# A change to a kernel

A Trainium2 kernel in raw Bass. Each change is traced through the code before it is run; then its result is given, and at the end why.

## The inputs

From the reference program:

~~~python
kernel_name = 'mk_lm_tower_d1_tok_ids768_r4_34b917'
~~~

The reference program's inputs, by name, type and shape:

~~~text
x: int32 [8, 1024]
L0_tok_tok_table: float32 [50257, 192]
L0_tok_pos_table: float32 [16, 192]
L0_tok_carry_W: float32 [192, 192]
L0_attn_conv_w: float32 [12, 3, 16, 4]
L0_attn_conv_b: float32 [12, 3, 16]
L0_attn_mem_Wq: float32 [4, 16, 16]
L0_attn_mem_Wk: float32 [4, 16, 16]
L0_attn_mem_Wv: float32 [4, 128, 16]
L0_attn_mem_Wg_w: float32 [4, 1, 16]
L0_attn_mem_Wg_b: float32 [4, 1]
L0_attn_mem_Wout: float32 [4, 16, 128]
L0_attn_gate_w: float32 [384, 192]
L0_attn_router_w: float32 [12, 192]
L0_attn_router_b: float32 [12]
L0_attn_mixg_w: float32 [192, 192]
L0_attn_mixg_b: float32 [192]
L0_attn_mix_w: float32 [192, 192]
L0_attn_mix_b: float32 [192]
L0_ffn_in_weight: float32 [768, 192]
L0_ffn_in_bias: float32 [768]
L0_ffn_out_weight: float32 [768, 192]
~~~

## The kernel

This version passes the check below. Parts that the changes do not touch are left out, as marked.

~~~python
from contextlib import ExitStack
import concourse.bass as bass
from concourse import mybir
F32 = mybir.dt.float32
F32R = mybir.dt.float32r
I32 = mybir.dt.int32
U32 = mybir.dt.uint32
ALU = mybir.AluOpType
ACT = mybir.ActivationFunctionType
P = 128
C = 192
C2 = C - P
B, T = 8, 1024
HALF = 512
NG = B * T // HALF
NJ = HALF // P
HD = 16
NH = 12
HID = 768
NC = HID // P
CH = 64
EPS = 1e-5
TAPS = 4
DILATIONS = [(1, 2, 4), (1, 1, 1), (4, 8, 16), (8, 16, 32), (32, 64, 128), (64, 128, 64),
             (64, 128, 256), (1, 100, 200), (1, 125, 250), (1, 256, 512), (3, 9, 27), (5, 25, 125)]
MEM_HEADS = (6, 7, 8, 9)
ORDER = [h for h in range(NH) if h not in MEM_HEADS] + list(MEM_HEADS)
FIRST_MEM = NH - len(MEM_HEADS)
NM = len(MEM_HEADS)
TRI = 3
NT = NH // TRI
DIGIT_AT = 32
DIGIT_ROWS = 2 * DIGIT_AT + HD
GW = 2 * C + NH
def history(place, stage):
    return min(HALF, (TAPS - 1) * DILATIONS[ORDER[place]][stage])
def tap_range(half, shift):
    lo = HALF + shift if half == 0 else max(HALF, shift)
    return (lo, 2 * HALF), (lo - shift, 2 * HALF - shift)
def lm_tower(nc, x, tok, posT, pos_tab, carryT, conv, memq, memk, memv, memo, memg, membg,
             gateT, router_b, mixgT, mixg_b, mixT, mix_b, finT, fin_b, fout, digits, ident, mask, out):
    with ExitStack() as ctx:
        def sb(name, shape, dt=F32):
            return ctx.enter_context(nc.sbuf_tensor(name, shape, dt))
        def sem(name):
            return ctx.enter_context(nc.semaphore(name))
        def scratch(name, shape):
            return nc.dram_tensor(name, shape, F32, kind="Internal").ap()
        bank = [ctx.enter_context(nc.psum_tensor(f"bank{i}", [P, 512], F32)) for i in range(8)]
# ... lines 50 to 126 left out
        S = {n: sem(n) for n in names}
# ... lines 128 to 135 left out
            spans[name] = (raw1[:, at1:at1 + n1], raw2[:, at2:at2 + n2])
            at1, at2 = at1 + n1, at2 + n2
        assert at1 <= TRI * 2 * HALF and at2 <= TRI * 2 * HALF
        WEIGHTS = {"gate": ((spans["gate"][0], gate_h[:, :], gate_l[:, :]), (spans["gate"][1], gate2_h[:, :], gate2_l[:, :])),
                   "mixg": ((spans["mixg"][0], mixg_h[:, :], mixg_l[:, :]), (spans["mixg"][1], mixg2_h[:, :], mixg2_l[:, :])),
                   "mix": ((spans["mix"][0], mix_h[:, :], mix_l[:, :]), (spans["mix"][1], mix2_h[:, :], mix2_l[:, :])),
                   "fin": ((spans["fin"][0], fin_h[:, :], fin_l[:, :]), (spans["fin"][1], fin2_h[:, :], fin2_l[:, :])),
                   "fout": ((spans["fout"][0], fout_h[:, :, :].rearrange("p k c -> p (k c)"),
                             fout_l[:, :, :].rearrange("p k c -> p (k c)")),)}
        cols, at = {}, 0
        for name, n in (("carry1", C), ("carry2", C), ("posT1", HD), ("posT2", HD), ("qT1", HD), ("qT2", HD),
                        ("memk", C2), ("memq", C2), ("memv", C2), ("memo", C2), ("memg", 1), ("tabs", C)):
            cols[name] = slice(at, at + n)
            at += n
        digit_sb = heads[0:DIGIT_ROWS, :, :].rearrange("p a b -> p (a b)")[:, 0:T]
        taps_at, init_at, hy_at = {}, {}, {}
        n_taps = n_init = n_hy = 0
        for half in range(2):
            for t in range(NT):
# ... lines 155 to 176 left out
        def before(half, t):
            n = half * NT + t - 1
            return None if n < 0 else (n // NT, n % NT)
        def view(ap, name, rows=P):
            return ap[0:rows, cols[name]]
        def bank_jc(i):
            return bank[i][:, 0:2 * C].rearrange("p (j c) -> p j c", j=2)
        def bank_g(i):
            return bank[i][:, 0:4 * (C2 + 1)].rearrange("p (c n) -> p c n", c=4)
        block = ctx.enter_context(nc.Block())
        @block.sync
        def _(sp):
# ... lines 189 to 195 left out
            for name, src in (("gate", gateT), ("mixg", mixgT), ("mix", mixT), ("fin", finT)):
                first, second = spans[name]
                sp.dma_start(first, src[0:P, :]).then_inc(S[f"ld_{name}"], 16)
                sp.dma_start(second[0:C2, :], src[P:C, :]).then_inc(S[f"ld_{name}"], 16)
                sp.dma_start(second[C2:P, :], src[P:C, :]).then_inc(S[f"ld_{name}"], 16)
            sp.dma_start(spans["fout"][0].rearrange("p (k c) -> p k c", k=NC),
                         fout.rearrange("(k p) c -> p k c", p=P)).then_inc(S["ld_fout"], 16)
            for dst, src in ((mixg_bh[:, :], mixg_b[0:P, :]), (mixg_bh2[:, :], mixg_b[P:C, :]),
                             (mix_b_sb[:, :], mix_b.partition_broadcast(P)), (fin_b_sb[:, :], fin_b)):
# ... lines 205 to 207 left out
            def store_h(g, p):
                sp.wait_ge(S["h_ready"], g + 1)
                sp.dma_start(h_dram[g], res[:, p, :, :].rearrange("p j c -> p (j c)")).then_inc(h_stored[p], 16)
            def store_x(g, p, b, half):
                span = slice(half * HALF, (half + 1) * HALF)
                sp.wait_ge(S["x_ready"], 2 * (g + 1))
                sp.dma_start(x_dram[b, 0:P, span], big1[:, p, :]).then_inc(x_stored[p], 16)
                sp.dma_start(x_dram[b, P:C, span], big2[0:C2, p, :]).then_inc(x_stored[p], 16)
                sp.wait_ge(S["hw_half"], g + 1)
                sp.dma_start(hw_dram[:, b, span], hw_row[:, p, :]).then_inc(x_stored[p], 16)
            def store_y(g, p, b, half):
                sp.wait_ge(S["y_ready"], g + 1)
                sp.dma_start(y_dram[b, :, half * HALF:(half + 1) * HALF], y_sb[:, p, :]).then_inc(y_stored[p], 16)
            def load_x0(half, t):
                prev = before(half, t)
                for p in range(2):
                    sp.wait_ge(x_stored[p], 48 * 4 * (half + 1))
                if prev:
                    sp.wait_ge(S["taps_done"], taps_at[(*prev, 0)])
                for s in range(TRI):
                    place = t * TRI + s
                    lo = HALF if half == 0 else HALF - history(place, 0)
                    at = lo - HALF * (1 - half)
                    sp.dma_start(win[0][:, s, lo:2 * HALF],
                                 x_dram[:, place * HD:(place + 1) * HD, at:HALF * (half + 1)]).then_inc(S["x0_loaded"], 16)
# ... lines 233 to 247 left out
            def save_tail(half, t, stage):
                sp.wait_ge(S["taps_done"], taps_at[half, t, stage])
                for s in range(TRI):
                    place = t * TRI + s
                    n = history(place, stage + 1)
                    sp.dma_start(tail_dram[stage][place, :, HALF - n:HALF],
                                 win[stage + 1][:, s, 2 * HALF - n:2 * HALF]).then_inc(tail_saved[stage], 16)
            def load_tail(t, stage):
                prev = before(1, t)
                sp.wait_ge(tail_saved[stage], 16 * NH)
                sp.wait_ge(S["taps_done"], taps_at[(*prev, stage + 1)])
                for s in range(TRI):
                    place = t * TRI + s
                    n = history(place, stage + 1)
                    sp.dma_start(win[stage + 1][:, s, HALF - n:HALF],
                                 tail_dram[stage][place, :, HALF - n:HALF]).then_inc(tail_loaded[stage], 16)
            def store_heads(half, t):
                sp.wait_ge(S["taps_done"], taps_at[half, t, 2])
                for s in range(TRI):
                    place = t * TRI + s
                    sp.dma_start(o_dram[:, place * HD:(place + 1) * HD, half * HALF:(half + 1) * HALF],
                                 heads[:, s, :]).then_inc(S["o_stored"], 16)
            def after_unit(half, t, stage):
                more = t + 1 < NT
                if stage < 2 and half == 0:
                    save_tail(half, t, stage)
                if stage == 0 and more:
                    load_x0(half, t + 1)
                if stage == 1 and half == 1 and more:
                    load_tail(t + 1, 0)
                if stage == 2:
                    store_heads(half, t)
                    if more:
                        load_hy(half, t + 1)
                        if half == 1:
                            load_tail(t + 1, 1)
            def after_units(g, slots):
                for slot in slots:
                    for part in parts_in(g, slot):
                        if is_last(*part):
                            after_unit(*part[:3])
            def load_group(g, p, b, half):
                if not isinstance(g, int) or g >= 2:
                    sp.wait_ge(S["q_ready"], 2 * (g - 1))
                    sp.wait_ge(S["o_lo_ready"], 2 * (g - 1))
                    sp.wait_ge(S["h2_ready"], g - 1)
                span = slice(half * HALF, (half + 1) * HALF)
                sp.dma_start(big1[:, p, :], o_dram[b, 0:P, span]).then_inc(o_loaded[p], 16)
                sp.dma_start(big2[0:C2, p, :], o_dram[b, P:C, span]).then_inc(o_loaded[p], 16)
                sp.dma_start(res[:, p, :, :].rearrange("p j c -> p (j c)"), h_dram[g]).then_inc(r_loaded[p], 16)
            def store_out(g, p, b, half):
                sp.wait_ge(S["out_ready"], g + 1)
                sp.dma_start(out[b, half * HALF:(half + 1) * HALF, :].rearrange("(j p) c -> p j c", p=P),
                             h2[:, p, :, :]).then_inc(out_stored[p], 16)
            store_h(0, 0)
            store_h(1, 1)
            for g in (0, 1):
                store_x(g, g % 2, g, 0)
                store_h(g + 2, g % 2)
            with sp.Fori(1, 4) as i:
                for k in range(2):
                    g = 2 * i + k
                    store_x(g, k, g, 0)
                    store_y(g - 2, k, g - 2, 0)
                    store_h(g + 2, k)
            load_x0(0, 0)
            for g in range(B, NG):
                store_x(g, g % 2, g - B, 1)
                store_y(g - 2, g % 2, (g - 2) % B, (g - 2) // B)
                if g + 2 < NG:
                    store_h(g + 2, g % 2)
                if g == B:
                    load_hy(0, 0)
                after_units(g, range(4))
            for g in (NG - 2, NG - 1):
# ... lines 323 to 327 left out
            sp.wait_ge(S["o_stored"], 16 * NH)
            for p in range(2):
                sp.wait_ge(h_stored[p], 16 * NG // 2)
            load_group(0, 0, 0, 0)
            load_group(1, 1, 1, 0)
            for part in PARTS[1][:LEAD]:
                if is_last(*part):
                    after_unit(*part[:3])
            for g in range(B):
                after_units(NG + g, range(3))
                if g == B - 2:
                    sp.wait_ge(S["o_stored"], 2 * 16 * NH)
                load_group(g + 2, g % 2, (g + 2) % B, (g + 2) // B)
                after_units(NG + g, range(3, NC))
                store_out(g, g % 2, g, 0)
            with sp.Fori(B // 2, NG // 2 - 1) as i:
                for k in range(2):
                    g = 2 * i + k
                    load_group(g + 2, k, g + 2 - B, 1)
                    store_out(g, k, g - B, 1)
            for g in (NG - 2, NG - 1):
                store_out(g, g % 2, g - B, 1)
            for p in range(2):
                sp.wait_ge(out_stored[p], 16 * NG // 2)
        @block.gpsimd
        def _(pool):
            nc.gpsimd.memset(half_neg[:, :], -0.5).then_inc(S["pool_consts"], 1)
            def gather(g):
                p = g % 2
                if g >= 2:
                    pool.wait_ge(S["n_ready"], g - 1)
                    pool.wait_ge(h_stored[p], 16 * (g // 2))
                half, b = g // B, g % B
                for j in range(NJ):
                    row = (b * T + half * HALF) // P + j
                    nc.gpsimd.indirect_dma_start(
                        out=res[:, p, j, :], out_offset=None, in_=tok,
                        in_offset=bass.IndirectOffsetOnAxis(ap=idx[:, row:row + 1], axis=0)).then_inc(gathered[p], 16)
            def power(k, p):
                pool.wait_ge(S["var_ready"], k + 1)
                nc.gpsimd.tensor_tensor(rstd[:, p, :], var[:, p, :], half_neg[:, :], ALU.pow).then_inc(S["rstd_ready"], 1)
            pool.wait_ge(S["idx_ready"], 1)
            gather(0)
            gather(1)
            pool.wait_ge(S["pool_consts"], 1)
            power(0, 0)
            gather(2)
            def masks(g):
                if g == 0:
                    pool.wait_ge(S["ld_mem"], 16 * 7)
                pool.wait_ge(S["step_done"], 8 * g + 7)
                if g:
                    pool.wait_ge(S["y_mm"], g)
                first = zero_st[:, :] if g < B else st_mid[:, g - B, :]
                nc.gpsimd.tensor_tensor(st_bd[:, 0, :], first, mask_sb[:, :], ALU.mult).then_inc(S["masked"], 1)
                nc.gpsimd.tensor_tensor(st_bd[:, 1:8, :], st[:, :, :],
                                        mask_sb[:, :].rearrange("p (o c) -> p o c", o=1).to_broadcast((C2, 7, C2)),
                                        ALU.mult).then_inc(S["masked"], 1)
            def low_weights():
                n = 2
                for name in ("mixg", "mix", "fin", "fout"):
                    for raw, high, low in WEIGHTS[name]:
                        n += 1
                        pool.wait_ge(S["w_hi"], n)
                        nc.gpsimd.tensor_tensor(low, raw, high.bitcast(F32), ALU.subtract).then_inc(S["weights_ready"], 1)
            for g in range(NG):
                if g + 1 < NG:
                    power(g + 1, (g + 1) % 2)
                if g >= 2:
                    masks(g - 2)
                if g + 3 < NG:
                    gather(g + 3)
                if g == 1:
                    low_weights()
            masks(NG - 2)
            masks(NG - 1)
            def low_parts(g, p):
                pool.wait_ge(S["o_hi_ready"], 2 * g + 1)
                nc.gpsimd.tensor_tensor(o_lo[:, :], big1[:, p, :], o_hi[:, :].bitcast(F32), ALU.subtract).then_inc(S["o_lo_ready"], 1)
                pool.wait_ge(S["o_hi_ready"], 2 * g + 2)
                pool.wait_ge(S["o_lo_ready"], 2 * g + 1)
                nc.gpsimd.tensor_tensor(o_2[C2:P, :], big2[0:C2, p, :], o_2[0:C2, :].bitcast(F32), ALU.subtract).then_inc(S["o_lo_ready"], 1)
                pool.wait_ge(r_loaded[p], 16 * (g // 2 + 1) if isinstance(g, int) else 8 * (g - p) + 16)
                pool.wait_ge(S["o_lo_ready"], 2 * g + 2)
                nc.gpsimd.tensor_tensor(res[:, p, :, :], res[:, p, :, :],
                                        mix_b_sb[:, :].rearrange("p (o c) -> p o c", o=1).to_broadcast((P, NJ, C)),
                                        ALU.add).then_inc(S["res_biased"], 1)
                pool.wait_ge(S["q_hi_ready"], 2 * g + 1)
                nc.gpsimd.tensor_tensor(q_lo[:, :], q1[:, :], q_hi[:, :].bitcast(F32), ALU.subtract).then_inc(S["q_lo_ready"], 1)
                pool.wait_ge(S["q_hi_ready"], 2 * g + 2)
                pool.wait_ge(S["q_lo_ready"], 2 * g + 1)
                nc.gpsimd.tensor_tensor(q_2[C2:P, :], q2[:, :], q_2[0:C2, :].bitcast(F32), ALU.subtract).then_inc(S["q_lo_ready"], 1)
                pool.wait_ge(S["q_lo_ready"], 2 * g + 2)
                power(NG + g, p)
            pool.wait_ge(S["ld_bias"], 16 * 4)
            with pool.Fori(0, NG // 2) as i:
                for k in range(2):
                    low_parts(2 * i + k, k)
        @block.scalar
        def _(act):
            for dst, src in ((view(small, "memk", HD), memk), (view(small, "memq", HD), memq),
                             (view(small, "memv"), memv), (view(small, "memo"), memo),
                             (view(small, "memg", C2), memg), (mask_sb[:, :], mask), (router_bh[:, :], router_b)):
                act.dma_start(dst, src).then_inc(S["ld_mem"], 16)
            act.wait_ge(S["consts"], 3)
            act.dma_start(mem_rhs[C2:C2 + 1, 2 * C2:3 * C2], membg).then_inc(S["ld_membg"], 16)
            act.wait_ge(S["pool_consts"], 1)
# ... lines 435 to 438 left out
            def high_weights():
                act.wait_ge(S["w_half"], 7)
                for name in ("mixg", "mix", "fin", "fout"):
                    act.wait_ge(S[f"ld_{name}"], 16 if name == "fout" else 48)
                    for raw, high, _ in WEIGHTS[name]:
                        nc.scalar.copy(high, raw).then_inc(S["w_hi"], 1)
            def high_n(g, p, second=False):
                act.wait_ge(S["nT_ready"], (NG if second else 0) + g + 1)
                if not isinstance(g, int) or g >= 2:
                    if second:
                        act.wait_ge(S["in_mm"], NC * (g - 1))
                    else:
                        act.wait_ge(S["gate_mm"], 4 * (g - 1))
                nc.scalar.copy(n_hi[:, p, :], bank[0][:, :]).then_inc(S["nT_hi"], 1)
                nc.scalar.copy(n_2[0:C2, p, :], bank[1][0:C2, :]).then_inc(S["nT_hi"], 1)
            def gates(g, p, first=False):
                act.wait_ge(S["gate_mm"], 4 * g + 1)
                if not first:
# ... lines 457 to 465 left out
            def read_y(g, p):
                act.wait_ge(S["y_mm"], g + 1)
                if not (isinstance(g, int) and g < 2):
                    act.wait_ge(y_stored[p], 8 * (g - p))
                nc.scalar.copy(y_sb[:, p, :], bank[1][C2:P, :]).then_inc(S["y_ready"], 1)
            def memory_rows(g, first=False):
                if not first:
                    act.wait_ge(S["G_ready"], g)
                for half in range(2):
                    act.wait_ge(S["mem_mm"], 2 * g + half + 1)
                    tiles = slice(2 * half, 2 * half + 2)
                    nc.scalar.activation(mem_l[:, tiles, C2:P], bank_jc(6 + half)[:, :, 2 * C2:3 * C2], ACT.Tanh, scale=0.5).then_inc(S["mem_act"], 1)
                    nc.scalar.copy(mem_r[:, tiles, 0:C2], bank_jc(6 + half)[:, :, C2:2 * C2]).then_inc(S["mem_act"], 1)
            def start_unit(half, t, stage):
# ... lines 480 to 483 left out
                for s in range(TRI):
# ... lines 485 to 494 left out
                    nc.scalar.activation(dst, win[stage][:, s, HALF:2 * HALF], ACT.Identity,
                                         bias=conv_b[:, place, stage:stage + 1],
                                         scale=conv_w3[:, place, stage:stage + 1]).then_inc(S["conv_init"], 1)
            def split_o(g, p):
                act.wait_ge(o_loaded[p], 32 * (g // 2 + 1) if isinstance(g, int) else 16 * (g - p) + 32)
                if not (isinstance(g, int) and g == 0):
                    act.wait_ge(S["mixg_mm"], 2 * g)
                nc.scalar.copy(o_hi[:, :], big1[:, p, :]).then_inc(S["o_hi_ready"], 1)
                nc.scalar.copy(o_2[0:C2, :], big2[0:C2, p, :]).then_inc(S["o_hi_ready"], 1)
            def mix_gates(g):
                act.wait_ge(S["mixg_mm"], 2 * g + 1)
                if isinstance(g, int) and g == 0:
                    act.wait_ge(S["x_ready"], 2 * NG)
                else:
                    act.wait_ge(S["q_ready"], 2 * g)
                nc.scalar.activation(tg1[:, :], bank[4][:, :], ACT.Tanh, bias=mixg_bh[:, :], scale=0.5).then_inc(S["tg_ready"], 1)
                act.wait_ge(S["mixg_mm"], 2 * g + 2)
                nc.scalar.activation(tg2[:, :], bank[5][0:C2, :], ACT.Tanh, bias=mixg_bh2[:, :], scale=0.5).then_inc(S["tg_ready"], 1)
            def split_q(g):
                act.wait_ge(S["q_ready"], 2 * g + 1)
                if not (isinstance(g, int) and g == 0):
                    act.wait_ge(S["mix_mm"], 2 * g)
                nc.scalar.copy(q_hi[:, :], q1[:, :]).then_inc(S["q_hi_ready"], 1)
                act.wait_ge(S["q_ready"], 2 * g + 2)
                nc.scalar.copy(q_2[0:C2, :], q2[:, :]).then_inc(S["q_hi_ready"], 1)
            def gelu(g, c):
                act.wait_ge(S["in_mm"], NC * g + c + 1)
                if not (isinstance(g, int) and g == 0 and c < 2):
                    act.wait_ge(S["hid_lo_ready"], NC * g + c - 1)
                nc.scalar.activation(hid[:, c % 2, :], bank[2 + c % 2][:, :], ACT.Gelu, bias=fin_b_sb[:, c:c + 1]).then_inc(S["gelu_done"], 1)
            def high_hid(g, c):
                act.wait_ge(S["gelu_done"], NC * g + c + 1)
                if not (isinstance(g, int) and g == 0 and c < 3):
                    act.wait_ge(S["out_mm"], NC * g + c - 2)
                nc.scalar.copy(hid_hi[:, c % 3, :], hid[:, c % 2, :]).then_inc(S["hid_hi_ready"], 1)
            def beside(g, slot):
                for half, t, stage, k in parts_in(g, slot):
                    if k == 1:
                        start_unit(half, t, stage)
            def first_pass(g, p, convs=False, first=False, reads_before=True, last=False):
                gates(g, p, first)
                if convs:
                    beside(g, 0)
                if not last:
                    high_n(g + 1, 1 - p)
                if reads_before:
                    read_y(g - 2, p)
                if convs:
                    beside(g, 1)
                memory_rows(g, first)
                if convs:
                    beside(g, 2)
                    beside(g, 3)
            def second_pass(g, p, convs=False, last=False):
                gelu(g, 0)
                gelu(g, 1)
                high_hid(g, 0)
                if not last:
                    mix_gates(g + 1)
                if convs:
                    beside(NG + g, 0)
                high_hid(g, 1)
                if not last:
                    split_q(g + 1)
                if convs:
                    beside(NG + g, 1)
                for c in range(2, NC):
                    gelu(g, c)
                    high_hid(g, c)
                    if convs and c < NC - 1:
                        beside(NG + g, c)
                if not last:
                    high_n(g + 1, 1 - p, second=True)
                if convs:
                    beside(NG + g, NC - 1)
            high_n(0, 0)
            first_pass(0, 0, first=True, reads_before=False)
            high_weights()
            first_pass(1, 1, reads_before=False)
            with act.Fori(1, B // 2) as i:
                for k in range(2):
                    first_pass(2 * i + k, k)
            for g in range(B, NG):
                first_pass(g, g % 2, convs=True, last=g == NG - 1)
            for g in (NG - 2, NG - 1):
                read_y(g, g % 2)
            for half, t, stage, k in PARTS[1][:LEAD]:
                if k == 1:
                    start_unit(half, t, stage)
            split_o(0, 0)
            mix_gates(0)
            split_q(0)
            high_n(0, 0, second=True)
            split_o(1, 1)
            for g in range(B):
                second_pass(g, g % 2, convs=True)
                split_o(g + 2, g % 2)
            with act.Fori(B // 2, NG // 2 - 1) as i:
                for k in range(2):
                    second_pass(2 * i + k, k)
                    split_o(2 * i + k + 2, k)
            second_pass(NG - 2, 0)
            second_pass(NG - 1, 1, last=True)
        @block.vector
        def _(dve):
            nc.vector.memset(mem_r[:, :, C2:C2 + 1], 1.0 / CH).then_inc(S["consts"], 1)
            nc.vector.memset(zero_st[:, :], 0.0).then_inc(S["consts"], 1)
            nc.vector.memset(mem_rhs[:, :], 0.0).then_inc(S["consts"], 1)
            nc.vector.memset(big2[C2:C2 + 1, :, :], 1.0).then_inc(S["consts"], 1)
            dve.wait_ge(S["ld_idx"], 32)
            nc.vector.tensor_copy(xf[:, :], xi[:, :]).then_inc(S["idx_f"], 1)
            dve.wait_ge(S["idx_t"], 1)
# ... lines 607 to 617 left out
            for raw, _, _ in WEIGHTS["gate"]:
                nc.vector.tensor_scalar(raw[:, 0:P], raw[:, 0:P], 0.5, None, ALU.mult)
                nc.vector.tensor_scalar(raw[:, 2 * P:2 * P + C2], raw[:, 2 * P:2 * P + C2], 0.5, None, ALU.mult).then_inc(S["w_half"], 1)
            dve.wait_ge(S["w_half"], 2)
            for raw, high, _ in WEIGHTS["gate"]:
                nc.vector.tensor_copy(high, raw).then_inc(S["w_hi"], 1)
            dve.wait_ge(S["w_hi"], 2)
            for raw, high, low in WEIGHTS["gate"]:
                nc.vector.tensor_tensor(low, raw, high.bitcast(F32), ALU.subtract).then_inc(S["gate_ready"], 1)
            def memory_weights():
                dve.wait_ge(S["mem_w_mm"], 2)
                dve.wait_ge(S["ld_mem"], 16 * 7)
                dve.wait_ge(S["consts"], 4)
                nc.vector.scalar_tensor_tensor(mem_rhs[0:C2, 0:C2], bank[1][0:C2, 64:128], 0.5, mask_sb[:, :], ALU.mult, ALU.mult).then_inc(S["mem_w_ready"], 1)
                nc.vector.tensor_tensor(mem_rhs[0:C2, C2:2 * C2], bank[1][0:C2, 128:192], mask_sb[:, :], ALU.mult).then_inc(S["mem_w_ready"], 1)
                nc.vector.tensor_scalar(mem_rhs[0:C2, 2 * C2:3 * C2], mask_sb[:, :], view(small, "memg", C2), None, ALU.mult).then_inc(S["mem_w_ready"], 1)
                nc.vector.tensor_scalar(router_bh[:, :], router_bh[:, :], 0.5, None, ALU.mult).then_inc(S["w_half"], 1)
            def second_pass_weights():
                dve.wait_ge(S["ld_bias"], 16 * 4)
                dve.wait_ge(S["ld_mix"], 48)
                nc.vector.tensor_scalar(mixg_bh[:, :], mixg_bh[:, :], 0.5, None, ALU.mult).then_inc(S["w_half"], 1)
                nc.vector.tensor_scalar(mixg_bh2[:, :], mixg_bh2[:, :], 0.5, None, ALU.mult).then_inc(S["w_half"], 1)
                for raw, _, _ in WEIGHTS["mix"]:
                    nc.vector.tensor_scalar(raw, raw, 0.5, None, ALU.mult).then_inc(S["w_half"], 1)
                dve.wait_ge(S["ld_conv"], 16 * B)
                nc.vector.tensor_scalar(conv_w3[:, :, :], conv_w[:, :, :, TAPS - 1], 1.0, None, ALU.add).then_inc(S["conv_w_ready"], 1)
# ... lines 644 to 661 left out
            def add_positions(g, p, half):
                dve.wait_ge(gathered[p], 16 * NJ * (g // 2 + 1) if isinstance(g, int) else 32 * (g - p) + 64)
                nc.vector.tensor_tensor(res[:, p, :, :], res[:, p, :, :], pos[:, half * NJ:(half + 1) * NJ, :], ALU.add).then_inc(S["h_ready"], 1)
            def embed(g, p, half):
                add_positions(g, p, half)
                dve.wait_ge(S["h_ready"], g + 1)
                statistics(g, res[:, p, :, :], p)
            def normalise(k, src, p, first=False):
                dve.wait_ge(S["rstd_ready"], k + 1)
                if not first:
                    dve.wait_ge(S["nT_ready"], k)
                for j in range(NJ):
                    i = nc.vector.tensor_scalar(nrm[:, j, :], src[:, j, :], mean[:, p, j:j + 1], rstd[:, p, j:j + 1], ALU.subtract, ALU.mult)
                i.then_inc(S["n_ready"], 1)
            def low_n(k, p):
                dve.wait_ge(S["nT_hi"], 2 * k + 1)
                nc.vector.tensor_tensor(n_lo[:, p, :], bank[0][:, :], n_hi[:, p, :].bitcast(F32), ALU.subtract)
                dve.wait_ge(S["nT_hi"], 2 * k + 2)
                nc.vector.tensor_tensor(n_2[C2:P, p, :], bank[1][0:C2, :], n_2[0:C2, p, :].bitcast(F32), ALU.subtract).then_inc(S["n_split"], 1)
            def gated1(g, p):
                if not (isinstance(g, int) and g < 2):
                    dve.wait_ge(x_stored[p], 24 * (g - p))
                dve.wait_ge(S["tanh_done"], 3 * g + 2)
                nc.vector.scalar_tensor_tensor(big1[:, p, :], tg1[:, :], 1.0, bank[2][:, :], ALU.add, ALU.mult).then_inc(S["x_ready"], 1)
                dve.wait_ge(S["tanh_done"], 3 * g + 3)
                nc.vector.tensor_scalar(hw_row[:, p, :], hw_row[:, p, :], 0.5, 0.5, ALU.mult, ALU.add).then_inc(S["hw_half"], 1)
            def gated2(g, p):
                if not (isinstance(g, int) and g < 2):
                    dve.wait_ge(S["y_mm"], g - 1)
                nc.vector.scalar_tensor_tensor(big2[0:C2, p, :], tg2[:, :], 1.0, bank[4][0:C2, :], ALU.add, ALU.mult).then_inc(S["x_ready"], 1)
            def memory_keys(g):
                for half in range(2):
                    dve.wait_ge(S["mem_act"], 4 * g + 2 * half + 2)
                    tiles = slice(2 * half, 2 * half + 2)
                    nc.vector.scalar_tensor_tensor(mem_l[:, tiles, 0:C2], mem_l[:, tiles, C2:P], 1.0,
                                                   bank_jc(6 + half)[:, :, 0:C2], ALU.add, ALU.mult).then_inc(S["gx_ready"], 1)
            def decays(g, p):
                dve.wait_ge(S["G_ready"], g + 1)
                if not (isinstance(g, int) and g == 0):
                    dve.wait_ge(S["masked"], 2 * g)
                for k in range(2):
                    i = nc.vector.tensor_scalar(dec[:, p, 4 * k:4 * k + 4], bank_g(3 + 2 * k)[C2:P, :, C2], -0.5, 0.5, ALU.mult, ALU.add)
                i.then_inc(S["dec_ready"], 1)
# ... lines 705 to 716 left out
            def recurrence(g, p, b, half, embed_next=True):
                decays(g, p)
                if embed_next:
                    dve.wait_ge(S["h_ready"], g + 4)
                    statistics(g + 3, res[:, 1 - p, :, :], 1 - p, between=lambda n: state_step(g, p, b, half, n))
                for c in range(NJ + 2 if embed_next else 0, 8):
                    state_step(g, p, b, half, c)
            def part_of_unit(half, t, stage, k):
                def last_write(s, before):
                    done = [taps_at[key] for key in (((half, t, stage, s, "tap", n)) for n in range(1, before)) if key in taps_at]
                    if done:
                        dve.wait_ge(S["taps_done"], done[-1])
                    else:
                        dve.wait_ge(S["conv_init"], init_at[half, t, stage, s])
# ... lines 731 to 758 left out
            def mixed(g, p):
                if isinstance(g, int) and g == 0:
                    dve.wait_ge(o_loaded[0], 32)
                else:
                    dve.wait_ge(S["q_lo_ready"], 2 * g)
                dve.wait_ge(S["tg_ready"], 2 * g + 1)
                nc.vector.scalar_tensor_tensor(q1[:, :], tg1[:, :], 1.0, big1[:, p, :], ALU.add, ALU.mult).then_inc(S["q_ready"], 1)
                dve.wait_ge(S["tg_ready"], 2 * g + 2)
                nc.vector.scalar_tensor_tensor(q2[:, :], tg2[:, :], 1.0, big2[0:C2, p, :], ALU.add, ALU.mult).then_inc(S["q_ready"], 1)
            def attended(g, p):
                dve.wait_ge(S["res_biased"], g + 1)
                if not (isinstance(g, int) and g < 2):
                    dve.wait_ge(out_stored[p], 8 * (g - p))
                for k in range(2):
                    dve.wait_ge(S["mix_mm"], 2 * g + k + 1)
                    i = nc.vector.tensor_tensor(h2[:, p, 2 * k:2 * k + 2, :], bank_jc(4 + k), res[:, p, 2 * k:2 * k + 2, :], ALU.add)
                i.then_inc(S["h2_ready"], 1)
                dve.wait_ge(S["h2_ready"], g + 1)
                statistics(NG + g, h2[:, p, :, :], p)
            def low_hid(g, c):
                dve.wait_ge(S["hid_hi_ready"], NC * g + c + 1)
                nc.vector.tensor_tensor(hid_lo[:, c % 3, :], hid[:, c % 2, :], hid_hi[:, c % 3, :].bitcast(F32), ALU.subtract).then_inc(S["hid_lo_ready"], 1)
            def result(g, p):
                dve.wait_ge(S["out_mm"], NC * g + NC)
                for k in range(2):
                    i = nc.vector.tensor_tensor(h2[:, p, 2 * k:2 * k + 2, :], bank_jc(6 + k), h2[:, p, 2 * k:2 * k + 2, :], ALU.add)
                i.then_inc(S["out_ready"], 1)
            def beside(g, slot):
                for part in parts_in(g, slot):
                    part_of_unit(*part)
            def first_pass(g, p, b, half):
                if half == 0 or b + 1 < B:
                    normalise(g + 1, res[:, 1 - p, :, :], 1 - p)
                if half == 0:
                    add_positions(g + 2, p, 0 if not isinstance(g, int) or g + 2 < B else 1)
                elif b + 2 < B:
                    add_positions(g + 2, p, 1)
                gated1(g, p)
                gated2(g, p)
                if half:
                    beside(g, 0)
                if half == 0 or b + 1 < B:
                    low_n(g + 1, 1 - p)
                if half:
                    beside(g, 1)
                if isinstance(g, int) and g == 0:
                    dve.wait_ge(S["h_ready"], 3)
                    statistics(2, res[:, 0, :, :], 0)
                elif isinstance(g, int) and g == B:
                    recurrence(g - 1, 1 - p, B - 1, 0)
                else:
                    recurrence(g - 1, 1 - p, b - 1, half, embed_next=half == 0 or b + 2 < B)
                if half:
                    beside(g, 2)
                memory_keys(g)
                if half:
                    beside(g, 3)
            def second_pass(g, p, convs=False, last=False):
                for c in range(NC):
                    if c == 3 and not last:
                        attended(g + 1, 1 - p)
                    if c == 5 and not last:
                        normalise(NG + g + 1, h2[:, 1 - p, :, :], 1 - p)
                    low_hid(g, c)
                    if c == 0 and not last:
                        mixed(g + 1, 1 - p)
                    if c == 5:
                        if not last:
                            low_n(NG + g + 1, 1 - p)
                        result(g, p)
                    if convs:
                        beside(NG + g, c)
            memory_weights()
            dve.wait_ge(S["pos_ready"], 2)
            embed(0, 0, 0)
            normalise(0, res[:, 0, :, :], 0, first=True)
# ... lines 835 to 861 left out
        def _(pe):
            def mm(dst, lhsT, rhs, start, stop):
                return nc.tensor.matmul(dst, lhsT, rhs, start=start, stop=stop)
            def mm5(dst, pairs):
                for n, (lhsT, rhs) in enumerate(pairs):
                    i = mm(dst, lhsT, rhs, n == 0, n == len(pairs) - 1)
                return i
# ... lines 869 to 895 left out
            def transposes(k):
                pe.wait_ge(S["n_ready"], k + 1)
                if not (isinstance(k, int) and k == 0):
                    pe.wait_ge(S["n_split"], k)
                for j in range(NJ):
                    nc.tensor.transpose(bank[0][:, j * P:(j + 1) * P], nrm[:, j, 0:P], id_sb[:, :])
                for j in range(NJ):
                    i = nc.tensor.transpose(bank[1][0:C2, j * P:(j + 1) * P], nrm[:, j, P:C], id_sb[:, :])
                i.then_inc(S["nT_ready"], 1)
            def gate(g, p, b, lo, hi):
                mm5(bank[b][0:hi - lo, :], [(gate_h[:, lo:hi], n_hi[:, p, :]), (gate_l[:, lo:hi], n_hi[:, p, :]),
                                            (gate_h[:, lo:hi], n_lo[:, p, :]), (gate2_h[:, lo:hi], n_2[:, p, :]),
                                            (gate2_l[:, lo:hi], n_2[:, p, :])]).then_inc(S["gate_mm"], 1)
# ... lines 909 to 920 left out
            def memory_rows(g, p, first=False):
                pe.wait_ge(S["x_ready"], 2 * g + 2)
                for j in range(NJ):
                    if j % 2 == 0 and not first:
                        pe.wait_ge(S["gx_ready"], 2 * g - 1 + j // 2)
                    i = mm(bank_jc(6 + j // 2)[:, j % 2, :], big2[:, p, j * P:(j + 1) * P], mem_rhs[:, :], True, True)
                    if j % 2:
                        i.then_inc(S["mem_mm"], 1)
            def writes(g):
                pe.wait_ge(S["tanh_done"], 3 * min(NG, g + 2) if isinstance(g, int) else 3 * g + 6)
                pe.wait_ge(S["gx_ready"], 2 * g + 2)
                for j in range(NJ):
                    for r in range(2):
                        rows = slice(r * CH, (r + 1) * CH)
                        i = mm(bank_g(3 + 2 * r)[:, j, :], mem_l[rows, j, :], mem_r[rows, j, :], True, True)
                i.then_inc(S["G_ready"], 1)
            def reads_can_start(g):
                pe.wait_ge(S["masked"], 2 * g + 2)
                if not (isinstance(g, int) and g == 0):
                    pe.wait_ge(S["y_ready"], g)
            def reads(g, p):
                for c in range(8):
                    i = mm(bank[1][C2:P, c * CH:(c + 1) * CH], st_bd[:, c, :], big2[0:C2, p, c * CH:(c + 1) * CH], True, True)
                i.then_inc(S["y_mm"], 1)
            def first_pass(g, p, reads_before=True, last=False):
                gates(g, p, reads_before=reads_before)
                if not last:
                    transposes(g + 1)
                if reads_before:
                    reads(g - 2, p)
                writes(g - 1)
                memory_rows(g, p)
            def mix_gates(g):
                pe.wait_ge(S["o_lo_ready"], 2 * g + 2)
                if not (isinstance(g, int) and g == 0):
                    pe.wait_ge(S["h2_ready"], g)
                for b, lo, hi in ((4, 0, P), (5, P, C)):
                    mm5(bank[b][0:hi - lo, :], [(mixg_h[:, lo:hi], o_hi[:, :]), (mixg_l[:, lo:hi], o_hi[:, :]),
                                                (mixg_h[:, lo:hi], o_lo[:, :]), (mixg2_h[:, lo:hi], o_2[:, :]),
                                                (mixg2_l[:, lo:hi], o_2[:, :])]).then_inc(S["mixg_mm"], 1)
            def mix(g):
                pe.wait_ge(S["q_lo_ready"], 2 * g + 2)
                for j in range(NJ):
                    cut = slice(j * P, (j + 1) * P)
                    i = mm5(bank_jc(4 + j // 2)[:, j % 2, :],
                            [(q_hi[:, cut], mix_h[:, :]), (q_hi[:, cut], mix_l[:, :]), (q_lo[:, cut], mix_h[:, :]),
                             (q_2[:, cut], mix2_h[:, :]), (q_2[:, cut], mix2_l[:, :])])
                    if j % 2:
                        i.then_inc(S["mix_mm"], 1)
            def ffn_in(g, c, p):
                if c == 0:
                    pe.wait_ge(S["n_split"], NG + g + 1)
                if not (isinstance(g, int) and g == 0 and c < 2):
                    pe.wait_ge(S["gelu_done"], NC * g + c - 1)
                cut = slice(c * P, (c + 1) * P)
                mm5(bank[2 + c % 2][:, :], [(fin_h[:, cut], n_hi[:, p, :]), (fin_l[:, cut], n_hi[:, p, :]),
                                            (fin_h[:, cut], n_lo[:, p, :]), (fin2_h[:, cut], n_2[:, p, :]),
                                            (fin2_l[:, cut], n_2[:, p, :])]).then_inc(S["in_mm"], 1)
            def ffn_out(g, c):
                if c == 0 and not (isinstance(g, int) and g == 0):
                    pe.wait_ge(S["out_ready"], g)
                pe.wait_ge(S["hid_lo_ready"], NC * g + c + 1)
                for j in range(NJ):
                    cut = slice(j * P, (j + 1) * P)
                    dst = bank_jc(6 + j // 2)[:, j % 2, :]
                    for n, (a, w) in enumerate(((hid_hi, fout_h), (hid_hi, fout_l), (hid_lo, fout_h))):
                        i = nc.tensor.matmul(dst, a[:, c % 3, cut], w[:, c, :], start=c == 0 and n == 0 and j % 2 == 0,
                                             stop=c == NC - 1 and n == 2, skip_group_check=True)
                i.then_inc(S["out_mm"], 1)
            def second_pass(g, p, last=False):
                ffn_in(g, 0, p)
                ffn_in(g, 1, p)
                if not last:
                    mix_gates(g + 1)
                ffn_in(g, 2, p)
                ffn_out(g, 0)
                ffn_in(g, 3, p)
                ffn_out(g, 1)
                if not last:
                    mix(g + 1)
                ffn_in(g, 4, p)
                ffn_out(g, 2)
                ffn_in(g, 5, p)
                ffn_out(g, 3)
                if not last:
                    transposes(NG + g + 1)
                ffn_out(g, 4)
                ffn_out(g, 5)
            pe.wait_ge(S["mem_w_ready"], 3)
            transposes(0)
            pe.wait_ge(S["gate_ready"], 2)
            pe.wait_ge(S["pos_ready"], 4)
            gates(0, 0, first=True, reads_before=False)
            transposes(1)
            pe.wait_ge(S["ld_membg"], 16)
            memory_rows(0, 0, first=True)
            first_pass(1, 1, reads_before=False)
# ... lines 1018 to 1023 left out
            first_pass(NG - 1, 1, last=True)
            reads_can_start(NG - 2)
            reads(NG - 2, 0)
            pe.wait_ge(S["step_done"], 8 * (NG - 1))
            writes(NG - 1)
            reads_can_start(NG - 1)
            reads(NG - 1, 1)
            pe.wait_ge(S["step_done"], 8 * NG)
            pe.wait_ge(S["gx_ready"], 2 * NG)
            pe.wait_ge(S["weights_ready"], 7)
            mix_gates(0)
            mix(0)
            transposes(NG)
            second_pass(0, 0)
            second_pass(1, 1)
            with pe.Fori(1, NG // 2 - 1) as i:
                for k in range(2):
                    second_pass(2 * i + k, k)
            second_pass(NG - 2, 0)
            second_pass(NG - 1, 1, last=True)
FINISH = TAPS
PARTS = [[(half, t, stage, k) for t in range(NT) for stage in range(3)
          for k in list(range(1, TAPS)) + ([FINISH] if stage == 2 else [])] for half in range(2)]
LEAD = 2 * (TAPS - 1)
FIRST_SLOTS = (0, 1, 2, 3, 3)
def is_last(half, t, stage, k):
    return k == (FINISH if stage == 2 else TAPS - 1)
def parts_in(g, slot):
    if g < NG:
        n = len(PARTS[0]) // B
        at = n * (g - B)
        return [PARTS[0][at + i] for i in range(n) if FIRST_SLOTS[i] == slot]
    at = LEAD + NC * (g - NG) + slot
    return PARTS[1][at:at + 1]
_IN_ORDER = ["x", "tok", "posT", "pos_tab", "carryT", "conv", "memq", "memk", "memv", "memo", "memg", "membg", "gateT",
# ... lines 1059 to 1061 left out
    def order(a, axis):
        parts = np.split(a, NH, axis=axis)
        return np.concatenate([parts[h] for h in ORDER], axis=axis)
# ... lines 1065 to 1067 left out
    mixg = order(order(np.asarray(i["L0_attn_mixg_w"]), 0), 1)
# ... lines 1069 to 1104 left out
def kernel(**inputs):
# ... lines 1106 to 1111 left out
    for name in _IN_ORDER:
        a = np.ascontiguousarray(operands[name])
        arrays[f"in_{name}"] = a
        args.append(nc.dram_tensor(f"in_{name}", a.shape, mybir.dt.from_np(a.dtype), kind="ExternalInput").ap())
    args.append(nc.dram_tensor("out_h", (B, T, C), F32, kind="ExternalOutput").ap())
# ... lines 1117 to 1120 left out
~~~

## The check

Each version is built for the chip and then run in the instruction-level simulator with its race detector on. The run must end, and the outputs must be finite and agree with the reference within bounds. A version can fail by a data race, a semaphore race, a deadlock, NaN or inf, wrong values, a read of memory that it has not written, or a refusal by the build. The simulator fills memory that was never written with NaN and refuses most reads of bytes that still belong to an earlier tile.

## Change 1, to the kernel above

~~~diff
--- before.py
+++ after.py
@@ -142,6 +142,7 @@
                    "fin": ((spans["fin"][0], fin_h[:, :], fin_l[:, :]), (spans["fin"][1], fin2_h[:, :], fin2_l[:, :])),
                    "fout": ((spans["fout"][0], fout_h[:, :, :].rearrange("p k c -> p (k c)"),
                              fout_l[:, :, :].rearrange("p k c -> p (k c)")),)}
+        SECOND_WEIGHTS = [w for name in ("mixg", "mix", "fin", "fout") for w in WEIGHTS[name]]
         cols, at = {}, 0
         for name, n in (("carry1", C), ("carry2", C), ("posT1", HD), ("posT2", HD), ("qT1", HD), ("qT2", HD),
                         ("memk", C2), ("memq", C2), ("memv", C2), ("memo", C2), ("memg", 1), ("tabs", C)):
@@ -334,11 +335,10 @@
                 if is_last(*part):
                     after_unit(*part[:3])
             for g in range(B):
-                after_units(NG + g, range(3))
                 if g == B - 2:
                     sp.wait_ge(S["o_stored"], 2 * 16 * NH)
                 load_group(g + 2, g % 2, (g + 2) % B, (g + 2) // B)
-                after_units(NG + g, range(3, NC))
+                after_units(NG + g, range(NC))
                 store_out(g, g % 2, g, 0)
             with sp.Fori(B // 2, NG // 2 - 1) as i:
                 for k in range(2):
@@ -383,13 +383,10 @@
                 nc.gpsimd.tensor_tensor(st_bd[:, 1:8, :], st[:, :, :],
                                         mask_sb[:, :].rearrange("p (o c) -> p o c", o=1).to_broadcast((C2, 7, C2)),
                                         ALU.mult).then_inc(S["masked"], 1)
-            def low_weights():
-                n = 2
-                for name in ("mixg", "mix", "fin", "fout"):
-                    for raw, high, low in WEIGHTS[name]:
-                        n += 1
-                        pool.wait_ge(S["w_hi"], n)
-                        nc.gpsimd.tensor_tensor(low, raw, high.bitcast(F32), ALU.subtract).then_inc(S["weights_ready"], 1)
+            def low_weight(n):
+                raw, high, low = SECOND_WEIGHTS[n]
+                pool.wait_ge(S["w_hi"], 3 + n)
+                nc.gpsimd.tensor_tensor(low, raw, high.bitcast(F32), ALU.subtract).then_inc(S["weights_ready"], 1)
             for g in range(NG):
                 if g + 1 < NG:
                     power(g + 1, (g + 1) % 2)
@@ -397,11 +394,11 @@
                     masks(g - 2)
                 if g + 3 < NG:
                     gather(g + 3)
-                if g == 1:
-                    low_weights()
+                if 2 <= g < 2 + len(SECOND_WEIGHTS):
+                    low_weight(g - 2)
             masks(NG - 2)
             masks(NG - 1)
-            def low_parts(g, p):
+            def low_o(g, p):
                 pool.wait_ge(S["o_hi_ready"], 2 * g + 1)
                 nc.gpsimd.tensor_tensor(o_lo[:, :], big1[:, p, :], o_hi[:, :].bitcast(F32), ALU.subtract).then_inc(S["o_lo_ready"], 1)
                 pool.wait_ge(S["o_hi_ready"], 2 * g + 2)
@@ -412,17 +409,26 @@
                 nc.gpsimd.tensor_tensor(res[:, p, :, :], res[:, p, :, :],
                                         mix_b_sb[:, :].rearrange("p (o c) -> p o c", o=1).to_broadcast((P, NJ, C)),
                                         ALU.add).then_inc(S["res_biased"], 1)
+            def low_q(g):
                 pool.wait_ge(S["q_hi_ready"], 2 * g + 1)
                 nc.gpsimd.tensor_tensor(q_lo[:, :], q1[:, :], q_hi[:, :].bitcast(F32), ALU.subtract).then_inc(S["q_lo_ready"], 1)
                 pool.wait_ge(S["q_hi_ready"], 2 * g + 2)
                 pool.wait_ge(S["q_lo_ready"], 2 * g + 1)
                 nc.gpsimd.tensor_tensor(q_2[C2:P, :], q2[:, :], q_2[0:C2, :].bitcast(F32), ALU.subtract).then_inc(S["q_lo_ready"], 1)
                 pool.wait_ge(S["q_lo_ready"], 2 * g + 2)
-                power(NG + g, p)
             pool.wait_ge(S["ld_bias"], 16 * 4)
-            with pool.Fori(0, NG // 2) as i:
-                for k in range(2):
-                    low_parts(2 * i + k, k)
+            low_o(0, 0)
+            low_q(0)
+            low_o(1, 1)
+            power(NG, 0)
+            with pool.Fori(0, NG // 2 - 1) as i:
+                for k in range(2):
+                    g = 2 * i + k
+                    low_q(g + 1)
+                    low_o(g + 2, k)
+                    power(NG + g + 1, 1 - k)
+            low_q(NG - 1)
+            power(2 * NG - 1, 1)
         @block.scalar
         def _(act):
             for dst, src in ((view(small, "memk", HD), memk), (view(small, "memq", HD), memq),
@@ -545,28 +551,28 @@
                 if convs:
                     beside(g, 2)
                     beside(g, 3)
-            def second_pass(g, p, convs=False, last=False):
+            def second_pass(g, p, convs=False, ahead=2):
+                if ahead:
+                    mix_gates(g + 1)
                 gelu(g, 0)
                 gelu(g, 1)
                 high_hid(g, 0)
-                if not last:
-                    mix_gates(g + 1)
+                if ahead:
+                    split_q(g + 1)
                 if convs:
                     beside(NG + g, 0)
                 high_hid(g, 1)
-                if not last:
-                    split_q(g + 1)
                 if convs:
                     beside(NG + g, 1)
                 for c in range(2, NC):
                     gelu(g, c)
                     high_hid(g, c)
-                    if convs and c < NC - 1:
+                    if c == 2 and ahead == 2:
+                        split_o(g + 2, p)
+                    if c == NC - 1 and ahead:
+                        high_n(g + 1, 1 - p, second=True)
+                    if convs:
                         beside(NG + g, c)
-                if not last:
-                    high_n(g + 1, 1 - p, second=True)
-                if convs:
-                    beside(NG + g, NC - 1)
             high_n(0, 0)
             first_pass(0, 0, first=True, reads_before=False)
             high_weights()
@@ -584,17 +590,15 @@
             split_o(0, 0)
             mix_gates(0)
             split_q(0)
+            split_o(1, 1)
             high_n(0, 0, second=True)
-            split_o(1, 1)
             for g in range(B):
                 second_pass(g, g % 2, convs=True)
-                split_o(g + 2, g % 2)
             with act.Fori(B // 2, NG // 2 - 1) as i:
                 for k in range(2):
                     second_pass(2 * i + k, k)
-                    split_o(2 * i + k + 2, k)
-            second_pass(NG - 2, 0)
-            second_pass(NG - 1, 1, last=True)
+            second_pass(NG - 2, 0, ahead=1)
+            second_pass(NG - 1, 1, ahead=0)
         @block.vector
         def _(dve):
             nc.vector.memset(mem_r[:, :, C2:C2 + 1], 1.0 / CH).then_inc(S["consts"], 1)
@@ -814,15 +818,15 @@
                 if half:
                     beside(g, 3)
             def second_pass(g, p, convs=False, last=False):
+                if not last:
+                    mixed(g + 1, 1 - p)
                 for c in range(NC):
                     if c == 3 and not last:
                         attended(g + 1, 1 - p)
-                    if c == 5 and not last:
+                    if c == 4 and not last:
                         normalise(NG + g + 1, h2[:, 1 - p, :, :], 1 - p)
                     low_hid(g, c)
-                    if c == 0 and not last:
-                        mixed(g + 1, 1 - p)
-                    if c == 5:
+                    if c == NC - 1:
                         if not last:
                             low_n(NG + g + 1, 1 - p)
                         result(g, p)
@@ -987,24 +991,24 @@
                         i = nc.tensor.matmul(dst, a[:, c % 3, cut], w[:, c, :], start=c == 0 and n == 0 and j % 2 == 0,
                                              stop=c == NC - 1 and n == 2, skip_group_check=True)
                 i.then_inc(S["out_mm"], 1)
-            def second_pass(g, p, last=False):
+            def second_pass(g, p, ahead=2):
                 ffn_in(g, 0, p)
                 ffn_in(g, 1, p)
-                if not last:
-                    mix_gates(g + 1)
                 ffn_in(g, 2, p)
                 ffn_out(g, 0)
                 ffn_in(g, 3, p)
                 ffn_out(g, 1)
-                if not last:
+                if ahead:
                     mix(g + 1)
                 ffn_in(g, 4, p)
                 ffn_out(g, 2)
                 ffn_in(g, 5, p)
                 ffn_out(g, 3)
-                if not last:
+                if ahead:
                     transposes(NG + g + 1)
                 ffn_out(g, 4)
+                if ahead == 2:
+                    mix_gates(g + 2)
                 ffn_out(g, 5)
             pe.wait_ge(S["mem_w_ready"], 3)
             transposes(0)
@@ -1030,17 +1034,18 @@
             reads(NG - 1, 1)
             pe.wait_ge(S["step_done"], 8 * NG)
             pe.wait_ge(S["gx_ready"], 2 * NG)
-            pe.wait_ge(S["weights_ready"], 7)
+            pe.wait_ge(S["weights_ready"], len(SECOND_WEIGHTS))
             mix_gates(0)
             mix(0)
+            mix_gates(1)
             transposes(NG)
             second_pass(0, 0)
             second_pass(1, 1)
             with pe.Fori(1, NG // 2 - 1) as i:
                 for k in range(2):
                     second_pass(2 * i + k, k)
-            second_pass(NG - 2, 0)
-            second_pass(NG - 1, 1, last=True)
+            second_pass(NG - 2, 0, ahead=1)
+            second_pass(NG - 1, 1, ahead=0)
 FINISH = TAPS
 PARTS = [[(half, t, stage, k) for t in range(NT) for stage in range(3)
           for k in list(range(1, TAPS)) + ([FINISH] if stage == 2 else [])] for half in range(2)]
~~~

### Trace

1. The diff in order.
   - `SECOND_WEIGHTS` flattens the mixg, mix, fin and fout entries of `WEIGHTS`.
   - SP: `load_group(g + 2)` now runs before all six `after_units` slots (big1, big2, res; o_stored).
   - Pool: `low_weights()`, at g == 1, becomes `low_weight(g - 2)` for g = 2..8 (raw spans, w_hi, weights_ready).
   - Pool: `low_parts` splits into `low_o` and `low_q` with a skewed loop (o_lo, o_2, q_lo, q_2, res, rstd).
   - ACT: `mix_gates`, `split_q`, `split_o` and `high_n` move inside `second_pass`; the last calls use `ahead`.
   - DVE: `mixed(g + 1)` goes first, `normalise` moves to c == 4, and `low_n` and `result` sit at c == 5 after `low_hid`.
   - PE: `mix_gates` runs a group earlier (banks 4 and 5), and `mix_gates(1)` joins the prologue.

2. Count of the list: mixg 2, mix 2, fin 2, fout 1, so 7 entries. `low_weight(n)` waits w_hi 3+n, that is 3..9. Gate gives 2 and `high_weights` gives 7, so 9 is reached. PE waits weights_ready 7. The counts agree, and dtypes and operands are unchanged.

3. SP order. Does the `o_stored` wait at g == B-2 = 6 now precede a store it needs? `PARTS[1]` has 4*(9+1) = 40 entries and LEAD is 6. Index 39 is 6+6*5+3, so it belongs to group 5, slot 3. `after_units(NG+5, range(NC))` runs before g = 6, so every `store_heads` has been issued. At g = 0, `load_group(2)` waits q_ready 2, o_lo_ready 2 and h2_ready 1, all from group 0's prologue work. At g = 5 it waits q_ready 12, o_lo_ready 12 and h2_ready 6; `mixed(5)` and `attended(5)` belong to second_pass(4). Nothing there needs the later slots. It closes.

4. Second pass, banks 4 and 5. Can `mix_gates(g+2)` overwrite the mix output of g+1? It waits `h2_ready` g+2, the increment of `attended(g+1)`; for `mix_gates(1)` that is h2_ready 1. `mix(g+1)` waits q_lo_ready 2g+4, which follows both tanh reads through q1 and q2. It closes for g = 0, 7 and 13; at g = 14, ahead=1 skips it.

5. o_hi, o_lo and o_2. `split_o(g+2)` waits mixg_mm 2(g+2), so PE has consumed g+1. `low_o` waits o_hi_ready before writing. q_hi is rewritten after mix_mm 2(g+1), q_lo after q_hi_ready, and q1 after q_lo_ready 2(g+1). For the expression index, r_loaded is 8*(g+2-k)+16, which is 32 for group 2, matching 16*2. These close.

6. A cycle? In second_pass(g), Pool puts `low_o(g+2)` before `power(NG+g+1)`, which `normalise` needs ahead of low_hid 4. `low_o(g+2)` needs `split_o(g+2)`, after high_hid 2. That needs gelu 2 (in_mm 6g+3, hid_lo_ready 6g+1) and out_mm 6g, none of them behind low_hid 4. It also needs `load_group(g+2)`, behind store_out(g-1), which needs only result(g-1). `attended(g+1)` at c == 3 needs mix(g+1), issued after out 1, which needs low_hid 1. PE's transposes need `normalise`, before low_hid 4; out 4 follows. `high_n` follows high_hid 5, so low_hid 5 can run before `low_n`. No cycle appears. The last trip, g = 15, has no lookahead.

7. The moved weight reads. The raw spans come from raw1 and raw2 (definitions left out), bounded by `at1 <= TRI * 2 * HALF` = 3072 columns. A window holds exactly that, since `win[...][:, s, 0:2*HALF]` has three s. On this evidence the raw weights are staged in convolution windows. Raw1 columns: gate 2*192+12 = 396, mixg 396..588, mix 588..780, fin 780..1548, fout 1548..2700. When does a window get other data, and is the fout read ordered before it?

8. The reads in time. `low_weight(6)`, the fout residual, runs at Pool g = 8, after `power(9)`, `masks(6)` and `gather(11)`. `gather(11)` waits `n_ready` 10, set by `normalise(9)` in DVE first_pass(8). `low_weight(5)`, the second fin part in raw2, runs at g = 7, after `gather(10)` waits n_ready 9.

9. The first overwrites. SP issues `load_x0(0, 0)` before its g = B iteration. Its waits are `x_stored[p]` 48*4 = 192 for both p, that is stores of groups 0..7; for t = 0 there is no taps wait. It writes win[0] columns 512..1023 of each s, flat 512..1023, 1536..2047 and 2560..3071. ACT `start_unit(0,0,0)` runs in slot 0 of first_pass(8); the next stage's start is PARTS[0][3], slot 3 of group 8. The activation destination lines are left out, but DVE taps and `save_tail` use `win[stage + 1]` as the stage's output.

10. Does x_stored 192 imply that Pool is past the reads? x_ready of group 7 follows DVE `normalise(8)`, which needs rstd_ready 9, hence `power(8)` at Pool g = 7. That precedes `low_weight(5)` in program order, and is far from `low_weight(6)` at g = 8. If raw1 is win[0], the fout read at 1548..2700 overlaps the DMA with no ordering. Before the change the reads were issued at g == 1, ahead of `power(3)` and all later Pool signals that feed group 7, so the x_stored chain covered them.

11. If raw1 is win[1], the slot 0 writes of group 8 are concerned. ACT gets there after `gates(8)` and before `high_n(9)`; nothing printed on that path needs Pool past g = 7. Slot 3 is reached after `read_y(6)`, y_mm 7, which needs masked 14, set by `masks(6)` at Pool g = 8, still before `low_weight(6)`. `power(10)`, the first signal after that read, feeds `normalise(10)` in first_pass(9). So win[2] is uncovered in slot 3 too, on the printed waits.

12. Could an existing wait cover it? The only printed wait on weights_ready is PE's, after the first pass. The heads of `start_unit` and `part_of_unit` are left out and cannot be judged, but `load_x0` is printed in full and has none. The Trainium skill's overview says engines synchronise only through semaphores and that unsynchronised access to the same memory is a real hazard; Pool's program order does not hold back SP or ACT.

13. Weighing. The second-pass skew closes, on banks 4 and 5 by `pe.wait_ge(S["h2_ready"], g)`. The delayed raw-weight reads on Pool are unordered with the refilling of convolution windows around group 8. The exact window is unseen, yet each candidate is rewritten before a signal that follows `low_weight(6)`. Wrong residual weights might result, but the unordered pair is met first, so a data race is the forecast.

Verdict before the run: it fails with a data race (chance of passing: 15 in 100).

### Result

The version failed with a data race.

~~~text
RaceCondition: Single-core race (core 0)
READ(win0) without proper synchronization with prior op WRITE(win0) that updates x0_loaded to 32, but this READ only waited on x0_loaded >= 0. The prior op is SDMA packets on HWDGE queue of SP (qSPDynamicHW) engines 0,1,2,3,4,5,6,7 (#74 on engine 0).
Prior Instruction I-189 :  SP DMACopy out=[dt.float32@win0_set+1536:[[3072, 128], [1, 1], [1, 512]]] in=[dt.float32@x_dram_set+16384:[[196608, 8], [1024, 16], [1, 512]]] queue=qSPDynamicHW mode=Copy oob_is_err=True cce_op=AluOpType.bypass single_packet=False ant_dge_precooked=False  update:S[x0_loaded]+=16
Current Instruction I-857 :  PL TensorTensor wait:S[w_hi]>=9 out=[dt.float32r@fout_l_set:[[1152, 128], [1, 1152]]] in=[dt.float32@win0_set+1548:[[3072, 128], [1, 1152]], dt.float32@fout_h_set:[[1152, 128], [1, 1152]]] op=AluOpType.subtract  update:S[weights_ready]++1
~~~

## Trying a fix

Steps 9 and 10 found this. I-189 is `load_x0(0, 0)` writing win0 from column 1536; I-857 is `low_weight(6)`, waiting `w_hi` 9 and reading 1548 to 2699. SP must wait for all seven residuals before its first window load.

~~~diff
--- before.py
+++ after.py
@@ -312,4 +312,5 @@
                     store_y(g - 2, k, g - 2, 0)
                     store_h(g + 2, k)
+            sp.wait_ge(S["weights_ready"], len(SECOND_WEIGHTS))
             load_x0(0, 0)
             for g in range(B, NG):
~~~

Only the seven `low_weight` calls increment `weights_ready` in the printed code, so 7 orders every raw read before the load. Later windows are likely covered through `x0_loaded`, whose consuming wait is left out. The new deadlock risk looks closed: `gather(11)` needs `normalise(9)`, which opens `first_pass(8)`, and `store_h(9)`, already issued. Left-out heads and a hidden second-pass fault remain possible. Chance of passing: 88 in 100.

The patched version passed the check.

The run confirms that a `weights_ready` wait of 7 before `load_x0(0, 0)` removes the race without deadlock in the simulator; the patched version was not run on a chip. It cures the fault and keeps the whole change. Given up is some overlap: that load and the later SP stores queue behind Pool's g = 8 round. That later windows are covered through `x0_loaded` rests on left-out lines.

## Why change 1 failed

The deciding rule is the Trainium skill's: engines are ordered only by semaphores. In the first kernel, `low_weights()` ran at g == 1, ahead of `power(3)`. That signal feeds `normalise(3)`, in DVE's `first_pass(2)`, and through it the later stores counted by `x_stored`. A chip could be harmed: the DMA can replace raw fout before `raw - high` is formed, giving a wrong `fout_l`.

The trace in hindsight. Steps 7 to 10 decided it, and their column sums and counts hold.

That raw1 lies in a convolution window was inferred from the size assertion, because the definition is left out. The message confirms win0, which settles the doubt between step 10 and the alternatives of step 11. Where raw2 lies stays unseen.

The closures of the second-pass skew in steps 3 to 6 agree with the patched version, which keeps those lines.

To carry over. When reads of staged data are moved later on one engine, find the first refill of that buffer by any other engine or DMA. Then check that its waits reach, directly or through a chain of other semaphores, a signal that the reader gives at the completion of its last read or later. A signal given before that read, even in the same loop round, does not cover it. Check in the same way any other refill that is not itself ordered after that first one.
